# Layernormed graph attention with masked softmax, ELU and residual over 8192 nodes

A Trainium2 kernel in raw Bass, and a series of changes to it. Each change is traced through the code, then its result is given.

The kernel handles 64 row tiles of 128 nodes in a software pipeline: `periods` emits some rounds of three tiles as straight code, runs the rest in a loop, and drains at the end, on every engine. DVE forms masked logits, tracks row maxima and shifts the logits; PE transposes 1024-column blocks into `turned`, ACT takes their exponentials into `weights`, and PE sums them against `ent` into one of three `sumsT` banks. DVE copies those sums, PE turns them back into `sums`, and DVE divides and adds the ReLU of the layernormed row, after which ACT and Pool apply ELU and the residual. Per-tile buffers are rings of three slots, while `sumsT_sb`, `full_sums` and `inv_den` are single buffers. Counting semaphores order the engines, and within ACT, DVE and Pool the dependent instructions too.

## The reference

~~~python
import numpy as np
import jax
import jax.numpy as jnp
def _softmax(x, axis=-1):
    return jax.nn.softmax(x, axis=axis)
def _gelu(x):
    return jax.nn.gelu(x, approximate=True)
def _silu(x):
    return jax.nn.silu(x)
def _sigmoid(x):
    return jax.nn.sigmoid(x)
def _layernorm(x, axis=-1, eps=1e-5):
    m = jnp.mean(x, axis=axis, keepdims=True)
    v = jnp.var(x, axis=axis, keepdims=True)
    return (x - m) / jnp.sqrt(v + eps)
def _scatter_add(tgt, idx, src, axis=0):
    return tgt.at[idx].add(src)
def _segment_sum(src, seg, n):
    return jax.ops.segment_sum(src, seg, n)
kernel_name = 'mk_adj_preln_d1_adj_64_7ad53e'
def setup_inputs(seed: int = 0):
    np.random.seed(seed)
    _w = jnp.asarray
    def _rec_inputs():
        import jax
        import jax.numpy as jnp
        _gk = jax.random.key(seed)
        x = -9.806e-05 + 1 * jax.random.normal(jax.random.fold_in(_gk, 1), (8192, 64), jnp.float32)
        _a = jax.random.bernoulli(jax.random.fold_in(_gk, 2), 0.000488281, (8192, 8192))
        _a = jnp.logical_or(_a, jnp.swapaxes(_a, -1, -2))
        _a = jnp.logical_or(_a, jnp.eye(8192, dtype=bool))
        adj = _a.astype(jnp.int32)
        return x, adj
    x, adj = _rec_inputs()
    def _L0_gnn_setup():
        import jax, jax.numpy as jnp
        import numpy as np
        ALPHA = 0.2
        NEG_BIG = -9000000000000000.0
        key = jax.random.key(seed)
        k1, k2, k3, k4, k5 = jax.random.split(key, 5)
        N, M, F_in, F_out = (8192, 8192, 64, 64)
        item_embs = jax.random.normal(k1, (N, F_in), dtype=jnp.float32)
        entity_embs = jax.random.normal(k2, (M, F_in), dtype=jnp.float32)
        adj = jax.random.randint(k3, (N, M), 0, 2, dtype=jnp.int32)
        W = jax.random.normal(k4, (F_in, F_out), dtype=jnp.float32)
        a = jax.random.normal(k5, (2 * F_out, 1), dtype=jnp.float32)
        return {'item_embs': item_embs, 'entity_embs': entity_embs, 'adj': adj, 'W': W, 'a': a}
    _L0_gnn_all = _L0_gnn_setup()
    _L0_gnn_in = {k: v for k, v in _L0_gnn_all.items() if k in ('entity_embs', 'W', 'a', )}
    del _L0_gnn_all
    return {
        "x": x,
        "adj": adj,
        "L0_gnn_entity_embs": _L0_gnn_in["entity_embs"],
        "L0_gnn_W": _L0_gnn_in["W"],
        "L0_gnn_a": _L0_gnn_in["a"],
    }
def reference(x, adj, L0_gnn_entity_embs, L0_gnn_W, L0_gnn_a):
    import jax
    import jax.numpy as jnp
    def _L0_gnn_ref(item_embs, entity_embs, adj, W, a):
        import jax, jax.numpy as jnp
        import numpy as np
        ALPHA = 0.2
        NEG_BIG = -9000000000000000.0
        F_out = W.shape[1]
        Wh = item_embs @ W
        We = entity_embs @ W
        a1 = a[:F_out, 0]
        a2 = a[F_out:, 0]
        scores = (Wh @ a1)[:, None] + (We @ a2)[None, :]
        e = jnp.where(scores > 0, scores, ALPHA * scores)
        e = jnp.where(adj > 0, e, NEG_BIG)
        attention = jax.nn.softmax(e, axis=1)
        entity_emb_weighted = attention @ entity_embs
        h_prime = entity_emb_weighted + item_embs
        return jax.nn.elu(h_prime)
    h = jnp.maximum(_layernorm(x, axis=-1), 0.0)
    x = x + _L0_gnn_ref(h, L0_gnn_entity_embs, adj, L0_gnn_W, L0_gnn_a)
    return x
_drawn_inputs = setup_inputs
def setup_inputs(seed=0):
    import zlib
    import numpy as np
    out = dict(_drawn_inputs(seed))
    spreads = {}
    factors = {}
    for name, (base, spread) in spreads.items():
        noise = np.random.default_rng([zlib.crc32(name.encode()), seed]).standard_normal(out[name].shape)
        drawn = base * np.exp(spread * noise) if base else spread * noise
        out[name] = jnp.asarray(drawn.astype(out[name].dtype))
    for name, factor in factors.items():
        out[name] = (out[name] * factor).astype(out[name].dtype)
    return out
~~~

## The kernel

This version passes the check below.

~~~python
import concourse.bass as bass
from concourse import mybir
from contextlib import ExitStack
def graph_attention_kernel(nc, x, adj, entity, W, a, out):
    F32, BF16, I32 = mybir.dt.float32, mybir.dt.bfloat16, mybir.dt.int32
    ALU = mybir.AluOpType
    ACT = mybir.ActivationFunctionType
    AX = mybir.AxisListType
    P = nc.NUM_PARTITIONS
    N, F = x.shape
    M = entity.shape[0]
    NT = N // P
    NJ = M // P
    CH = 2048
    NC = M // CH
    BLK = 1024
    NB = M // BLK
    JB = BLK // P
    BPC = CH // BLK
    FA = F + 1
    BANK = 512
    SLOPE = 0.2
    UNIT = 2.0 ** -60
    EPS = 1e-5
    LOWEST = -3.0e38
    HUGE = 2.0 ** 40
    RING = 3
    ROUNDS = NT // RING
    PEELED = 3
    with ExitStack() as es:
        def sb(name, shape, dt=F32):
            return es.enter_context(nc.sbuf_tensor(name, shape, dt))
        def ps(name, shape):
            return es.enter_context(nc.psum_tensor(name, shape, F32))
        def sem(name):
            return es.enter_context(nc.semaphore(name))
        logits = sb("logits", [P, RING, M])
        adj_buf = sb("adj_buf", [P, 2, CH], I32)
        mask_buf = sb("mask_buf", [P, 2, CH], BF16)
        relu_buf = sb("relu_buf", [P, 2, CH])
        s2_rows = sb("s2_rows", [P, M])
        ent = sb("ent", [P, NJ, FA])
        weights = sb("weights", [P, 2, JB, P])
        ident = sb("ident", [P, P])
        w_sb = sb("w_sb", [F, F])
        wT_sb = sb("wT_sb", [F, F])
        a_sb = sb("a_sb", [F, 2])
        a_wide = sb("a_wide", [F, 2, P])
        u2_wide = sb("u2_wide", [F, P])
        u1_rows = sb("u1_rows", [P, 1, F])
        mean = sb("mean", [P, NT])
        var = sb("var", [P, NT])
        stats = sb("stats", [P, NT, 3])
        row = sb("row", [P, RING, 3])
        chunk_max = sb("chunk_max", [P, RING, NC])
        row_max = sb("row_max", [P, RING])
        row_lin = sb("row_lin", [P, RING])
        row_w = sb("row_w", [P, RING])
        row_bare = sb("row_bare", [P, RING])
        sumsT_sb = sb("sumsT_sb", [FA, P])
        inv_den = sb("inv_den", [P, 1])
        full_sums = sb("full_sums", [P, FA])
        ent_sum = sb("ent_sum", [P, FA])
        ones = sb("ones", [P, P])
        x_tile = sb("x_tile", [P, RING, F])
        h_tile = sb("h_tile", [P, RING, F])
        y_tile = sb("y_tile", [P, RING, F])
        neg_tile = sb("neg_tile", [P, RING, F])
        exp_tile = sb("exp_tile", [P, RING, F])
        out_tile = sb("out_tile", [P, RING, F])
        turned = ps("turned", [P, 2, JB, P])
        sumsT = ps("sumsT", [P, RING, BANK])
        sums = ps("sums", [P, BANK])
        x_all = logits[:, 2, 0:NT * F].rearrange("p (t f) -> p t f", f=F)
        tmp_all = logits[:, 2, NT * F:2 * NT * F].rearrange("p (t f) -> p t f", f=F)
        entT = logits[0:F, 1, :]
        s1x08, rstd, shift = stats[:, :, 0], stats[:, :, 1], stats[:, :, 2]
        wT_ps, u2_ps, u1_ps = sums[0:F, 0:F], sums[0:F, P:2 * P], sums[:, 2 * P:2 * P + F]
        ent_sum_ps = sums[:, 3 * P:3 * P + FA]
        params_here, ent_here, x_all_here = sem("params_here"), sem("ent_here"), sem("x_all_here")
        adj_here = [sem("adj_here0"), sem("adj_here1")]
        x_here = [sem(f"x_here{k}") for k in range(RING)]
        stored = [sem(f"stored{k}") for k in range(RING)]
        ident_step, ones_ready = sem("ident_step"), sem("ones_ready")
        wT_turned, wT_copied, wide_ready = sem("wT_turned"), sem("wT_copied"), sem("wide_ready")
        u_done, u_copied = sem("u_done"), sem("u_copied")
        entT_turned, entT_copied = sem("entT_turned"), sem("entT_copied")
        s2_done, s2_copied = sem("s2_done"), sem("s2_copied")
        ln_step, std_ready = sem("ln_step"), sem("std_ready")
        mask_ready = [sem("mask_ready0"), sem("mask_ready1")]
        z_ready, relu_ready = sem("z_ready"), sem("relu_ready")
        row_step, shifted = sem("row_step"), sem("shifted")
        block_turned, weights_ready = sem("block_turned"), sem("weights_ready")
        block_summed, sumsT_copied = sem("block_summed"), sem("sumsT_copied")
        sums_turned, y_step = sem("sums_turned"), sem("y_step")
        ent_summed, ent_sum_copied = sem("ent_summed"), sem("ent_sum_copied")
        h_ready, y_ready, neg_ready = sem("h_ready"), sem("y_ready"), sem("neg_ready")
        exp_ready, out_step = sem("exp_ready"), sem("out_step")
        block = es.enter_context(nc.Block())
        LN_STEPS = 11
        NS = M // BANK
        ROW_STEPS = 5
        OUT_STEPS = 4
        Y_STEPS = 2
        def periods(engine, body, last):
            for t in range(PEELED * RING):
                body(t, t % RING, t // RING)
            with engine.Fori(PEELED, ROUNDS, 1) as r:
                for k in range(RING):
                    body(r * RING + k, k, r)
            for t in range(ROUNDS * RING, last):
                body(t, t % RING, t // RING)
        def known_below(t, bound):
            return isinstance(t, int) and t < bound
        def in_range(t):
            return not isinstance(t, int) or 0 <= t < NT
        @block.sync
        def _(sp):
            sp.dma_start(w_sb[:, :], W[:, :]).then_inc(params_here, 16)
            for k in range(2):
                sp.dma_start(a_sb[:, k:k + 1], a[k * F:(k + 1) * F, :]).then_inc(params_here, 16)
            sp.dma_start(ent[:, :, 0:F], entity.rearrange("(c p) f -> p c f", p=P)).then_inc(ent_here, 16)
            sp.dma_start(x_all, x.rearrange("(t p) f -> p t f", p=P)).then_inc(x_all_here, 16)
            def load_tile(t, slot, r):
                for c in range(NC):
                    q = NC // 2 * t + c // 2
                    if not known_below(t, 1) or c >= 2:
                        sp.wait_ge(mask_ready[c % 2], q)
                    sp.dma_start(adj_buf[:, c % 2, :],
                                 adj[bass.ds(t * P, P), c * CH:(c + 1) * CH]).then_inc(adj_here[c % 2], 16)
            periods(sp, load_tile, NT)
        @block.gpsimd
        def _(pool):
            pool.memset(ent[:, :, F:FA], 1.0).then_inc(ones_ready, 1)
            pool.memset(ident[:, :], 0.0).then_inc(ident_step, 1)
            pool.wait_ge(ident_step, 1)
            pool.affine_select(out=ident[:, :], in_=ident[:, :], compare_op=ALU.not_equal, fill=1.0,
                               base=0, pattern=[[-1, P]], channel_multiplier=1).then_inc(ident_step, 1)
            pool.memset(ones[:, :], 1.0).then_inc(ones_ready, 1)
            pool.wait_ge(ones_ready, 2)
            def finish(t, slot, r):
                if not known_below(t, RING):
                    pool.wait_ge(stored[slot], 16 * r)
                pool.wait_ge(neg_ready, t + 1)
                pool.tensor_tensor(out_tile[:, slot, :], y_tile[:, slot, :], neg_tile[:, slot, :],
                                   ALU.add).then_inc(out_step, 1)
                pool.wait_ge(exp_ready, t + 1)
                pool.tensor_tensor(exp_tile[:, slot, :], exp_tile[:, slot, :], ones[:, 0:F],
                                   ALU.subtract).then_inc(out_step, 1)
                pool.wait_ge(out_step, OUT_STEPS * t + 2)
                pool.tensor_tensor(out_tile[:, slot, :], out_tile[:, slot, :], exp_tile[:, slot, :],
                                   ALU.add).then_inc(out_step, 1)
                pool.wait_ge(out_step, OUT_STEPS * t + 3)
                pool.tensor_tensor(out_tile[:, slot, :], out_tile[:, slot, :], x_tile[:, slot, :],
                                   ALU.add).then_inc(out_step, 1)
            periods(pool, finish, NT)
        @block.scalar
        def _(act):
            for q in range(NS):
                act.wait_ge(entT_turned, q + 1)
                nc.scalar.activation(entT[:, q * BANK:(q + 1) * BANK],
                                     turned[0:F, q % 2, 0:BANK // P, :], ACT.Copy).then_inc(entT_copied, 1)
            act.wait_ge(ent_summed, 1)
            nc.scalar.activation(ent_sum[:, :], ent_sum_ps, ACT.Copy).then_inc(ent_sum_copied, 1)
            act.wait_ge(ln_step, 6)
            nc.scalar.activation(rstd, var[:, :], ACT.Sqrt).then_inc(std_ready, 1)
            def make_relu(t, slot, c):
                n = NC * t + c
                act.wait_ge(z_ready, n + 1)
                if not known_below(t, 1) or c >= 2:
                    act.wait_ge(shifted, n - 1)
                act.wait_ge(row_step, ROW_STEPS * t + 1)
                nc.scalar.activation(relu_buf[:, c % 2, :], logits[:, slot, c * CH:(c + 1) * CH], ACT.Relu,
                                     bias=row[:, slot, 0:1], scale=4.0).then_inc(relu_ready, 1)
            def make_mask(t, c):
                q = NC // 2 * t + c // 2
                act.wait_ge(adj_here[c % 2], 16 * (q + 1))
                if not known_below(t, 1) or c >= 2:
                    act.wait_ge(z_ready, NC * t + c - 1)
                nc.scalar.activation(mask_buf[:, c % 2, :], adj_buf[:, c % 2, :], ACT.Relu, bias=1.0,
                                     scale=-1.0).then_inc(mask_ready[c % 2], 1)
            def make_weights(t, c):
                for b in range(c * BPC, (c + 1) * BPC):
                    act.wait_ge(block_turned, NB * t + b + 1)
                    if not known_below(t, 1) or b >= 2:
                        act.wait_ge(block_summed, NB * t + b - 1)
                    nc.scalar.activation(weights[:, b % 2, :, :], turned[:, b % 2, :, :],
                                         ACT.Exp).then_inc(weights_ready, 1)
            def make_h(t, slot, r):
                act.wait_ge(x_here[slot], 16 * (r + 1))
                if not known_below(t, RING):
                    act.wait_ge(y_ready, t - RING + 1)
                act.wait_ge(row_step, ROW_STEPS * t + 1)
                nc.scalar.activation(h_tile[:, slot, :], x_tile[:, slot, :], ACT.Relu,
                                     bias=row[:, slot, 2:3], scale=row[:, slot, 1:2]).then_inc(h_ready, 1)
            def make_neg(t, slot):
                act.wait_ge(y_ready, t + 1)
                if not known_below(t, RING):
                    act.wait_ge(out_step, OUT_STEPS * (t - RING + 1))
                nc.scalar.activation(neg_tile[:, slot, :], y_tile[:, slot, :], ACT.Relu,
                                     scale=-1.0).then_inc(neg_ready, 1)
            def make_exp(t, slot):
                act.wait_ge(neg_ready, t + 1)
                nc.scalar.activation(exp_tile[:, slot, :], neg_tile[:, slot, :], ACT.Exp,
                                     scale=-1.0).then_inc(exp_ready, 1)
            def load_x(t, slot):
                if not known_below(t, RING):
                    act.wait_ge(out_step, OUT_STEPS * (t - RING + 1))
                act.dma_start(x_tile[:, slot, :], x[bass.ds(t * P, P), :]).then_inc(x_here[slot], 16)
            def store_out(t, slot):
                act.wait_ge(out_step, OUT_STEPS * (t + 1))
                act.dma_start(out[bass.ds(t * P, P), :], out_tile[:, slot, :]).then_inc(stored[slot], 16)
            def period(t, slot, r):
                before, older = (slot - 1) % RING, (slot - 2) % RING
                for c in range(NC):
                    if in_range(t - 1):
                        make_relu(t - 1, before, c)
                    if c == 0 and in_range(t - 5):
                        store_out(t - 5, older)
                    if c == 1 and in_range(t):
                        make_mask(t, 3)
                    if c == 3 and in_range(t + 1):
                        make_mask(t + 1, 1)
                    if c == 0 and in_range(t - 2):
                        make_weights(t - 2, NC - 1)
                    if c > 0 and in_range(t - 1):
                        make_weights(t - 1, c - 1)
                    if c == 1 and in_range(t - 4):
                        make_neg(t - 4, before)
                    if c == 2 and in_range(t - 4):
                        make_exp(t - 4, before)
                    if c == 2 and in_range(t - 2):
                        make_h(t - 2, older, r if slot > 1 else r - 1)
                    if c == 3 and in_range(t - 1):
                        load_x(t - 1, before)
            make_mask(0, 1)
            periods(act, period, NT + 5)
            for slot in range(RING):
                act.wait_ge(stored[slot], 16 * len(range(slot, NT, RING)))
        @block.vector
        def _(dve):
            dve.wait_ge(params_here, 48)
            for k in range(2):
                dve.tensor_copy(a_wide[:, k, :], a_sb[:, k:k + 1].to_broadcast([F, P])).then_inc(wide_ready, 1)
            dve.wait_ge(wT_turned, 1)
            dve.tensor_copy(wT_sb[:, :], wT_ps).then_inc(wT_copied, 1)
            dve.wait_ge(u_done, 2)
            dve.tensor_copy(u2_wide[:, :], u2_ps).then_inc(u_copied, 1)
            dve.tensor_copy(u1_rows[:, 0, :], u1_ps).then_inc(u_copied, 1)
            def wide(col):
                return col.rearrange("p (t o) -> p t o", o=1).to_broadcast([P, NT, F])
            dve.wait_ge(x_all_here, 16)
            dve.tensor_reduce(mean[:, :], x_all, AX.X, ALU.add).then_inc(ln_step, 1)
            dve.wait_ge(ln_step, 1)
            dve.tensor_scalar(mean[:, :], mean[:, :], 1.0 / F, None, ALU.mult).then_inc(ln_step, 1)
            dve.wait_ge(ln_step, 2)
            dve.tensor_tensor(x_all, x_all, wide(mean[:, :]), ALU.subtract).then_inc(ln_step, 1)
            dve.wait_ge(ln_step, 3)
            dve.tensor_tensor(tmp_all, x_all, x_all, ALU.mult).then_inc(ln_step, 1)
            dve.wait_ge(ln_step, 4)
            dve.tensor_reduce(var[:, :], tmp_all, AX.X, ALU.add).then_inc(ln_step, 1)
            dve.wait_ge(ln_step, 5)
            dve.tensor_scalar(var[:, :], var[:, :], 1.0 / F, EPS, ALU.mult, ALU.add).then_inc(ln_step, 1)
            for q in range(NS):
                dve.wait_ge(s2_done, q + 1)
                dve.tensor_scalar(s2_rows[:, q * BANK:(q + 1) * BANK], sumsT[:, q % RING, :], UNIT, None,
                                  ALU.mult).then_inc(s2_copied, 1)
            dve.wait_ge(std_ready, 1)
            dve.reciprocal(rstd, rstd).then_inc(ln_step, 1)
            dve.wait_ge(ln_step, 7)
            dve.scalar_tensor_tensor(out=shift, in0=mean[:, :], scalar=-1.0, in1=rstd,
                                     op0=ALU.mult, op1=ALU.mult)
            dve.tensor_tensor(tmp_all, x_all, wide(rstd), ALU.mult).then_inc(ln_step, 1)
            dve.wait_ge(ln_step, 8)
            dve.wait_ge(u_copied, 2)
            dve.scalar_tensor_tensor(out=tmp_all, in0=tmp_all, scalar=0.0,
                                     in1=u1_rows[:, :, :].to_broadcast([P, NT, F]),
                                     op0=ALU.max, op1=ALU.mult).then_inc(ln_step, 1)
            dve.wait_ge(ln_step, 9)
            dve.tensor_reduce(s1x08, tmp_all, AX.X, ALU.add).then_inc(ln_step, 1)
            dve.wait_ge(ln_step, 10)
            dve.tensor_scalar(s1x08, s1x08, 1.0 - SLOPE, None, ALU.mult).then_inc(ln_step, 1)
            dve.wait_ge(ln_step, 11)
            def make_mask(t, c):
                q = NC // 2 * t + c // 2
                dve.wait_ge(adj_here[c % 2], 16 * (q + 1))
                if not known_below(t, 1) or c >= 2:
                    dve.wait_ge(z_ready, NC * t + c - 1)
                dve.tensor_scalar(mask_buf[:, c % 2, :], adj_buf[:, c % 2, :], 0.0, None,
                                  ALU.is_le).then_inc(mask_ready[c % 2], 1)
            def await_z(t, c):
                dve.wait_ge(mask_ready[c % 2], NC // 2 * t + c // 2 + 1)
                if not known_below(t, RING):
                    dve.wait_ge(block_turned, NB * (t - RING) + BPC * (c + 1))
            def make_z(t, slot, c):
                cols = slice(c * CH, (c + 1) * CH)
                dve.tensor_tensor_reduce(out=logits[:, slot, cols], in0=s2_rows[:, cols],
                                         in1=mask_buf[:, c % 2, :], scale=SLOPE / UNIT, scalar=LOWEST,
                                         op0=ALU.subtract, op1=ALU.max,
                                         accum_out=chunk_max[:, slot, c:c + 1]).then_inc(z_ready, 1)
            def row_a(t, slot):
                if not known_below(t, RING):
                    dve.wait_ge(h_ready, t - RING + 1)
                dve.tensor_copy(row[:, slot, :], stats[:, bass.ds(t, 1), :].squeeze(1)).then_inc(row_step, 1)
                dve.wait_ge(z_ready, NC * (t + 1))
                dve.tensor_reduce(row_max[:, slot:slot + 1], chunk_max[:, slot, :], AX.X,
                                  ALU.max).then_inc(row_step, 1)
            def row_b(t, slot):
                dve.wait_ge(row_step, ROW_STEPS * t + 2)
                dve.tensor_scalar(row_lin[:, slot:slot + 1], row_max[:, slot:slot + 1], 4.0,
                                  row[:, slot, 0:1], ALU.mult, ALU.add).then_inc(row_step, 1)
                dve.tensor_scalar(row_bare[:, slot:slot + 1], row_max[:, slot:slot + 1], -0.5 * SLOPE / UNIT,
                                  HUGE, ALU.is_le, ALU.mult).then_inc(row_step, 1)
            def row_c(t, slot):
                dve.wait_ge(row_step, ROW_STEPS * t + 4)
                dve.scalar_tensor_tensor(out=row_w[:, slot:slot + 1], in0=row_lin[:, slot:slot + 1], scalar=0.0,
                                         in1=row_max[:, slot:slot + 1], op0=ALU.max,
                                         op1=ALU.add).then_inc(row_step, 1)
            def shift_logits(t, slot, c):
                dve.wait_ge(row_step, ROW_STEPS * (t + 1))
                dve.wait_ge(relu_ready, NC * t + c + 1)
                cols = slice(c * CH, (c + 1) * CH)
                dve.scalar_tensor_tensor(out=logits[:, slot, cols], in0=logits[:, slot, cols],
                                         scalar=row_w[:, slot:slot + 1], in1=relu_buf[:, c % 2, :],
                                         op0=ALU.subtract, op1=ALU.add).then_inc(shifted, 1)
            def copy_sums(t, slot):
                dve.wait_ge(block_summed, NB * (t + 1))
                if not known_below(t, 1):
                    dve.wait_ge(sums_turned, t)
                dve.tensor_copy(sumsT_sb[:, :], sumsT[0:FA, slot, 0:P]).then_inc(sumsT_copied, 1)
            def y_a(t, slot):
                dve.wait_ge(sums_turned, t + 1)
                if not known_below(t, 1):
                    dve.wait_ge(y_ready, t)
                dve.scalar_tensor_tensor(out=full_sums[:, :], in0=ent_sum[:, :], scalar=row_bare[:, slot:slot + 1],
                                         in1=sums[:, 0:FA], op0=ALU.mult, op1=ALU.add).then_inc(y_step, 1)
            def y_b(t):
                dve.wait_ge(y_step, Y_STEPS * t + 1)
                dve.reciprocal(inv_den[:, :], full_sums[:, F:FA]).then_inc(y_step, 1)
            def y_c(t, slot):
                dve.wait_ge(y_step, Y_STEPS * t + 2)
                dve.wait_ge(h_ready, t + 1)
                if not known_below(t, RING):
                    dve.wait_ge(out_step, OUT_STEPS * (t - RING + 1))
                dve.scalar_tensor_tensor(out=y_tile[:, slot, :], in0=full_sums[:, 0:F], scalar=inv_den[:, :],
                                         in1=h_tile[:, slot, :], op0=ALU.mult, op1=ALU.add).then_inc(y_ready, 1)
            def period(t, slot, r):
                before, older = (slot - 1) % RING, (slot - 2) % RING
                for c in range(NC):
                    if in_range(t):
                        if c == 3 and in_range(t + 1):
                            make_mask(t + 1, 0)
                        make_z(t, slot, c)
                    if c == 0 and in_range(t - 1):
                        row_b(t - 1, before)
                    if c == 0 and in_range(t):
                        make_mask(t, 2)
                    if c == 0 and in_range(t - 1):
                        row_c(t - 1, before)
                    if c == 2 and in_range(t - 2):
                        copy_sums(t - 2, older)
                    if c == 2 and in_range(t - 3):
                        y_b(t - 3)
                    if c < NC - 1 and in_range(t):
                        await_z(t, c + 1)
                    if c == NC - 1 and in_range(t + 1):
                        await_z(t + 1, 0)
                    if in_range(t - 1):
                        shift_logits(t - 1, before, c)
                    if c == 1 and in_range(t - 3):
                        y_a(t - 3, slot)
                    if c == 2 and in_range(t - 3):
                        y_c(t - 3, slot)
                if in_range(t):
                    row_a(t, slot)
            make_mask(0, 0)
            await_z(0, 0)
            dve.wait_ge(ent_sum_copied, 1)
            periods(dve, period, NT + 3)
        @block.tensor
        def _(pe):
            pe.wait_ge(params_here, 48)
            pe.wait_ge(ident_step, 2)
            pe.transpose(wT_ps, w_sb[:, :], ident[0:F, 0:F]).then_inc(wT_turned, 1)
            pe.wait_ge(ent_here, 16)
            pe.wait_ge(wide_ready, 2)
            pe.wait_ge(wT_copied, 1)
            pe.matmul(u2_ps, wT_sb[:, :], a_wide[:, 1, :], start=True, stop=True).then_inc(u_done, 1)
            pe.matmul(u1_ps, a_wide[:, 0, :], wT_sb[:, :], start=True, stop=True).then_inc(u_done, 1)
            def turn_entities(q):
                if q >= 2:
                    pe.wait_ge(entT_copied, q - 1)
                for k in range(BANK // P):
                    last = pe.transpose(turned[0:F, q % 2, k, :], ent[:, q * (BANK // P) + k, 0:F], ident[:, :])
                last.then_inc(entT_turned, 1)
            turn_entities(0)
            pe.wait_ge(u_copied, 1)
            for q in range(NS):
                if q + 1 < NS:
                    turn_entities(q + 1)
                pe.wait_ge(entT_copied, q + 1)
                if q >= RING:
                    pe.wait_ge(s2_copied, q - RING + 1)
                pe.matmul(sumsT[:, q % RING, :], u2_wide[:, :], entT[:, q * BANK:(q + 1) * BANK],
                          start=True, stop=True).then_inc(s2_done, 1)
            pe.wait_ge(u_copied, 2)
            pe.wait_ge(ones_ready, 2)
            for g in range(NJ):
                last = pe.matmul(ent_sum_ps, ones[:, :], ent[:, g, :], start=(g == 0), stop=(g == NJ - 1))
            last.then_inc(ent_summed, 1)
            pe.wait_ge(s2_copied, NS)
            def turn_block(t, slot, b):
                pe.wait_ge(shifted, NC * t + b // BPC + 1)
                if not known_below(t, 1) or b >= 2:
                    pe.wait_ge(weights_ready, NB * t + b - 1)
                for k in range(JB):
                    j = b * BLK + k * P
                    last = pe.transpose(turned[:, b % 2, k, :], logits[:, slot, j:j + P], ident[:, :])
                last.then_inc(block_turned, 1)
            def sum_block(t, slot, b):
                pe.wait_ge(weights_ready, NB * t + b + 1)
                if b == 0 and not known_below(t, RING):
                    pe.wait_ge(sumsT_copied, t - RING + 1)
                for k in range(JB):
                    g = b * JB + k
                    last = pe.matmul(sumsT[0:FA, slot, 0:P], ent[:, g, :], weights[:, b % 2, k, :],
                                     start=(g == 0), stop=(g == NJ - 1))
                last.then_inc(block_summed, 1)
            def turn_back(t):
                pe.wait_ge(sumsT_copied, t + 1)
                if not known_below(t, 1):
                    pe.wait_ge(y_step, Y_STEPS * t - 1)
                pe.transpose(sums[:, 0:FA], sumsT_sb[:, :], ident[0:FA, 0:FA]).then_inc(sums_turned, 1)
            def period(t, slot, r):
                if in_range(t):
                    turn_block(t, slot, 0)
                for b in range(NB):
                    if in_range(t):
                        if b + 1 < NB:
                            turn_block(t, slot, b + 1)
                        sum_block(t, slot, b)
                    if b == 6 and in_range(t - 1):
                        turn_back(t - 1)
            periods(pe, period, NT + 1)
_INS = ['x', 'adj', 'L0_gnn_entity_embs', 'L0_gnn_W', 'L0_gnn_a']
def kernel(**inputs):
    import numpy as _np
    import concourse.bacc as _bacc
    from concourse import mybir as _mybir
    from concourse.bass_utils import run_bass_kernel_spmd as _run
    nc = _bacc.Bacc("TRN2", target_bir_lowering=False, num_devices=1)
    arrays, args = {}, []
    for name in _INS:
        v = _np.ascontiguousarray(inputs[name])
        arrays[f"in_{name}"] = v
        args.append(nc.dram_tensor(f"in_{name}", v.shape, _mybir.dt.from_np(v.dtype), kind="ExternalInput").ap())
    args.append(nc.dram_tensor("out_0", inputs['x'].shape, _mybir.dt.float32, kind="ExternalOutput").ap())
    graph_attention_kernel(nc, *args)
    r = _run(nc, [arrays], core_ids=[0])
    return r.results[0]["out_0"]
~~~

## The check

Each version is built for the chip and then run in the instruction-level simulator with its race detector on. The run must end, and the outputs must be finite and agree with the reference within bounds. A version can fail by a data race (a PSUM bank conflict among them), a semaphore race, a deadlock, NaN or inf, wrong values, a read of memory that it has not written, or a refusal by the build. The simulator fills memory that was never written with NaN and refuses most reads of bytes that still belong to an earlier tile.

## Change 1, to the kernel above

~~~diff
--- before.py
+++ after.py
@@ -26,7 +26,7 @@
     HUGE = 2.0 ** 40
     RING = 3
     ROUNDS = NT // RING
-    PEELED = 3
+    PEELED = 2
     with ExitStack() as es:
         def sb(name, shape, dt=F32):
             return es.enter_context(nc.sbuf_tensor(name, shape, dt))
@@ -211,12 +211,12 @@
                 act.wait_ge(out_step, OUT_STEPS * (t + 1))
                 act.dma_start(out[bass.ds(t * P, P), :], out_tile[:, slot, :]).then_inc(stored[slot], 16)
             def period(t, slot, r):
-                before, older = (slot - 1) % RING, (slot - 2) % RING
+                before = (slot - 1) % RING
                 for c in range(NC):
                     if in_range(t - 1):
                         make_relu(t - 1, before, c)
-                    if c == 0 and in_range(t - 5):
-                        store_out(t - 5, older)
+                    if c == 0 and in_range(t - 4):
+                        store_out(t - 4, before)
                     if c == 1 and in_range(t):
                         make_mask(t, 3)
                     if c == 3 and in_range(t + 1):
@@ -225,16 +225,16 @@
                         make_weights(t - 2, NC - 1)
                     if c > 0 and in_range(t - 1):
                         make_weights(t - 1, c - 1)
-                    if c == 1 and in_range(t - 4):
-                        make_neg(t - 4, before)
-                    if c == 2 and in_range(t - 4):
-                        make_exp(t - 4, before)
-                    if c == 2 and in_range(t - 2):
-                        make_h(t - 2, older, r if slot > 1 else r - 1)
-                    if c == 3 and in_range(t - 1):
-                        load_x(t - 1, before)
+                    if c == 1 and in_range(t - 3):
+                        make_neg(t - 3, slot)
+                    if c == 2 and in_range(t - 3):
+                        make_exp(t - 3, slot)
+                    if c == 2 and in_range(t - 1):
+                        make_h(t - 1, before, r if slot else r - 1)
+                    if c == 3 and in_range(t):
+                        load_x(t, slot)
             make_mask(0, 1)
-            periods(act, period, NT + 5)
+            periods(act, period, NT + 4)
             for slot in range(RING):
                 act.wait_ge(stored[slot], 16 * len(range(slot, NT, RING)))
         @block.vector
@@ -312,7 +312,7 @@
                 dve.tensor_scalar(row_bare[:, slot:slot + 1], row_max[:, slot:slot + 1], -0.5 * SLOPE / UNIT,
                                   HUGE, ALU.is_le, ALU.mult).then_inc(row_step, 1)
             def row_c(t, slot):
-                dve.wait_ge(row_step, ROW_STEPS * t + 4)
+                dve.wait_ge(row_step, ROW_STEPS * t + 3)
                 dve.scalar_tensor_tensor(out=row_w[:, slot:slot + 1], in0=row_lin[:, slot:slot + 1], scalar=0.0,
                                          in1=row_max[:, slot:slot + 1], op0=ALU.max,
                                          op1=ALU.add).then_inc(row_step, 1)
@@ -357,26 +357,26 @@
                         make_mask(t, 2)
                     if c == 0 and in_range(t - 1):
                         row_c(t - 1, before)
-                    if c == 2 and in_range(t - 2):
+                    if c == 1 and in_range(t - 2):
                         copy_sums(t - 2, older)
-                    if c == 2 and in_range(t - 3):
-                        y_b(t - 3)
+                    if c == 3 and in_range(t - 2):
+                        y_b(t - 2)
                     if c < NC - 1 and in_range(t):
                         await_z(t, c + 1)
                     if c == NC - 1 and in_range(t + 1):
                         await_z(t + 1, 0)
                     if in_range(t - 1):
                         shift_logits(t - 1, before, c)
-                    if c == 1 and in_range(t - 3):
-                        y_a(t - 3, slot)
-                    if c == 2 and in_range(t - 3):
-                        y_c(t - 3, slot)
+                    if c == 2 and in_range(t - 2):
+                        y_a(t - 2, older)
+                    if c == 3 and in_range(t - 2):
+                        y_c(t - 2, older)
                 if in_range(t):
                     row_a(t, slot)
             make_mask(0, 0)
             await_z(0, 0)
             dve.wait_ge(ent_sum_copied, 1)
-            periods(dve, period, NT + 3)
+            periods(dve, period, NT + 2)
         @block.tensor
         def _(pe):
             pe.wait_ge(params_here, 48)
@@ -439,7 +439,7 @@
                         if b + 1 < NB:
                             turn_block(t, slot, b + 1)
                         sum_block(t, slot, b)
-                    if b == 6 and in_range(t - 1):
+                    if b == 3 and in_range(t - 1):
                         turn_back(t - 1)
             periods(pe, period, NT + 1)
 _INS = ['x', 'adj', 'L0_gnn_entity_embs', 'L0_gnn_W', 'L0_gnn_a']
~~~

The change peels two rounds instead of three, runs the output stages up to one period earlier across ACT, DVE and PE, and lowers the `row_step` wait in `row_c`. Two things are to be checked: whether every wait of `copy_sums`, `turn_back` at `b == 3` and `y_a` can be met in the new engine orders, and whether `row_step` at `ROW_STEPS * t + 3` implies `row_lin` and `row_max` are written.

DVE period `t` issues `copy_sums(t - 2, older)` at `c == 1`, then `shift_logits(t - 1, before, 2)` and `y_a(t - 2, older)` at `c == 2`. `copy_sums` needs the last block of tile t-2, whose weights come from `make_weights(t - 2, NC - 1)` at ACT `c == 0` and whose shifts belong to DVE period t-1. Its `sums_turned` count comes from an earlier PE period.

PE reaches `turn_back` of tile t-2 in period t-1 after turning block 4, which needs `shifted` at 4(t-1)+3. DVE issues that shift after `copy_sums` and before `y_a`. Block 3's weights come from ACT `c == 2`. The `y_step` and `y_ready` waits name tile t-3, finished in DVE period t-1. No wait points forward, so all are met.

Per tile `row_step` rises five times, all on DVE: the `row` copy, `row_max`, `row_lin`, `row_bare`, `row_w`. The Trainium skill's PSUM page calls VectorE's queue strict FIFO, so 5t+3 covers `row_lin` and `row_max`, the only step results `row_c` reads. `shift_logits` waits for 5(t+1), covering `row_bare` before `y_a`.

Verdict: it passes the check.

Result: the version passed the check.

## Change 2, to the kernel above

~~~diff
--- before.py
+++ after.py
@@ -26,7 +26,7 @@
     HUGE = 2.0 ** 40
     RING = 3
     ROUNDS = NT // RING
-    PEELED = 3
+    PEELED = 2
     with ExitStack() as es:
         def sb(name, shape, dt=F32):
             return es.enter_context(nc.sbuf_tensor(name, shape, dt))
~~~

The change lowers `PEELED` from 3 to 2, so every engine's loop in `periods` starts at round 2 and takes in tiles 6 to 8 as well. Two things are to be checked: whether every tile index formed in the loop, down to `t - 5` in `store_out`, lies within range, and whether the `out_step` threshold in `make_neg(t - 4, before)` is satisfiable and sufficient at the first looped period.

With `PEELED` at 2 and `ROUNDS` at 21 the loop index t runs from 6 to 62. For a loop expression `in_range` returns true, so no stage is dropped. The deepest stage, `store_out(t - 5, older)`, takes tile 1 at t = 6, and `older` is then slot 1, the slot of tile 1. The highest is t + 1 = 63, the last tile. Every index formed in the loop exists.

`make_neg(t - 4, before)` takes tile 2 in slot 2 at t = 6. `known_below` is false for a loop expression, so the wait is emitted with 4 * (2 - 3 + 1) = 0, which `out_step` meets at once. Tile 2 is the first user of that `neg_tile` slot, so no earlier reader exists to wait for. At t = 7, tile 3 waits for 4, the four increments of `finish` on tile 0, which used slot 0 before.

The other stages guarded by `RING` see at least tile 3: `y_c` takes 3, `make_h` 4 and `load_x` 5. `make_h` uses round r - 1 = 1 and waits for 32, the loads of tiles 1 and 4 in slot 1. All these thresholds fit their tiles.

Verdict: it passes the check.

Result: the version passed the check.

## Change 3, to the kernel above

~~~diff
--- before.py
+++ after.py
@@ -330,8 +330,6 @@
                 dve.tensor_copy(sumsT_sb[:, :], sumsT[0:FA, slot, 0:P]).then_inc(sumsT_copied, 1)
             def y_a(t, slot):
                 dve.wait_ge(sums_turned, t + 1)
-                if not known_below(t, 1):
-                    dve.wait_ge(y_ready, t)
                 dve.scalar_tensor_tensor(out=full_sums[:, :], in0=ent_sum[:, :], scalar=row_bare[:, slot:slot + 1],
                                          in1=sums[:, 0:FA], op0=ALU.mult, op1=ALU.add).then_inc(y_step, 1)
             def y_b(t):
~~~

The change removes from `y_a` the wait on `y_ready` that followed its wait on `sums_turned`. Two things are to be checked: whether the previous tile's `y_b` and `y_c` have finished reading `full_sums` before `y_a` writes it again, and whether the previous tile's `y_c` has finished reading `inv_den` before the next `y_b` overwrites it.

`y_c` reads `full_sums[:, 0:F]`, and the next tile's `y_a` rewrites it behind only `dve.wait_ge(sums_turned, t + 1)`. That count comes from `turn_back`, which waits for `sumsT_copied` and for the previous `y_a` through `y_step`. DVE issues `copy_sums(t - 2, older)` before `y_b(t - 3)` and `y_c(t - 3, slot)` in one period, so neither wait covers that `y_c`.

While `make_z` runs, `row_a` waits on a `z_ready` increment issued after `y_c`. In period 64 the final shift follows `y_c`, and PE's last `turn_block` waits for it. In period 65 DVE ends with `copy_sums(63)`, `y_b(62)` and `y_c(62)`, and period 66 opens with `y_a(63)`. `y_c(62)` waits for `y_step` at 126, so `y_b(62)` has finished; nothing on the way to `y_a(63)` waits for `y_c(62)`.

`inv_den` holds: `y_b(63)` waits for 127, raised by `y_a(63)`, which follows `y_c(62)` in what the Trainium skill's TensorE page calls a strict FIFO. For `full_sums` that queue order alone is not enough: the race detector demands a semaphore between the read and the rewriting. The write to `full_sums` is a data race.

Verdict: it fails with a data race.

Result: the version failed with a data race.

~~~text
RaceCondition: Single-core race (core 0)
WRITE(full_sums) without proper synchronization with prior op READ(full_sums) which is DVE instruction #1502, but this WRITE is only synchronized with DVE instructions through #1501.
Prior Instruction I-2312 : DVE TensorScalarPtr wait:S[out_step]>=240 out=[dt.float32@y_tile_set+128:[[192, 128], [1, 64]]] in=[dt.float32@full_sums_set:[[65, 128], [1, 64]], dt.float32@inv_den_set:[[1, 128], [1, 1]], dt.float32@h_tile_set+128:[[192, 128], [1, 64]]] op0=AluOpType.mult reverse0=False op1=AluOpType.add reverse1=False apply_transpose=False is_tensor_scalar_addr=False is_scalar_tensor_tensor=True is_tensor_tensor_scan=False negate_second_output=False  update:S[y_ready]++1
[cut]
~~~
